# A change to a kernel

A Trainium2 kernel in Tile for eight cores. Each change is traced through the code before it is run; then its result is given, and at the end why.

## The inputs

From the reference program:

~~~python
kernel_name = 'mk_flamingo_gated_d2_seqx_r4_7fe27d'
~~~

The reference program's inputs, by name, type and shape, before any split over the cores:

~~~text
x: bfloat16 [32, 100, 256]
ctx_1024: bfloat16 [32, 361, 256]
g_xattn: bfloat16 [2]
g_ffn: bfloat16 [2]
L0_xattn_Q_weight: bfloat16 [256, 256]
L0_xattn_K_weight: bfloat16 [256, 256]
L0_xattn_V_weight: bfloat16 [256, 256]
L0_xattn_Q_A: bfloat16 [16, 256]
L0_xattn_Q_B: bfloat16 [256, 16]
L0_xattn_K_A: bfloat16 [16, 256]
L0_xattn_K_B: bfloat16 [256, 16]
L0_xattn_V_A: bfloat16 [16, 256]
L0_xattn_V_B: bfloat16 [256, 16]
L0_xattn_O_weight: bfloat16 [256, 256]
L0_ffn_gate_w: bfloat16 [8, 256]
L0_ffn_gate_b: bfloat16 [8]
L0_ffn_w1: bfloat16 [8, 1024, 256]
L0_ffn_b1: bfloat16 [8, 1024]
L0_ffn_w2: bfloat16 [8, 256, 1024]
L0_ffn_b2: bfloat16 [8, 256]
L1_ffn_w1: bfloat16 [1024, 256]
L1_ffn_b1: bfloat16 [1024]
L1_ffn_w2: bfloat16 [256, 1024]
L1_ffn_b2: bfloat16 [256]
L1_ffn_gamma: bfloat16 [256]
L1_ffn_beta: bfloat16 [256]
~~~

## The kernel

This version passes the check below. Parts that the changes do not touch are left out, as marked.

~~~python
from contextlib import ExitStack
from concourse import mybir
import concourse.bass as bass
ET = mybir.EngineType
ALU = mybir.AluOpType
AF = mybir.ActivationFunctionType
AX = mybir.AxisListType
BF = mybir.dt.bfloat16
F16 = mybir.dt.float16
F32 = mybir.dt.float32
I32 = mybir.dt.int32
U32 = mybir.dt.uint32
CORES = ("core_a", "core_b", "hbm")
GROUPS = [list(range(8))]
T = 100
NB = 4
NT = T * NB
D = 256
H = 1024
NE = 8
KS = [(0, 128), (128, 128), (256, 105)]
SK = 361
EPS = 1e-5
RND = 1536.0
def input_shard_spec():
    return {
        "x": (CORES, None, None),
        "ctx_1024": (CORES, None, None),
        "L0_ffn_w1": (CORES, None, None),
        "L0_ffn_w2": (CORES, None, None),
        "L1_ffn_w1": (CORES, None),
        "L1_ffn_w2": (None, CORES),
    }
def kernel(tc, ins, outs):
    nc = tc.nc
    V, S, G, PE = nc.vector, nc.scalar, nc.gpsimd, nc.tensor
    with tc.sbuf_pool(name="sb", bufs=1) as sb, tc.sbuf_pool(name="wk", bufs=4) as wk:
        early = ExitStack()
        late = ExitStack()
        ps1 = ExitStack()
        ea = early.enter_context(tc.sbuf_pool(name="ea", bufs=1))
        pT = ps1.enter_context(tc.psum_pool(name="pT", bufs=3))
        pM = ps1.enter_context(tc.psum_pool(name="pM", bufs=3))
        pA = ps1.enter_context(tc.psum_pool(name="pA", bufs=2))
        def tpsum(dt):
            n = 512 if dt == F32 else 1024
            return pT.tile([128, n], dt, name="tp", tag="tp")
        def mpsum():
            return pM.tile([128, 512], F32, name="mm", tag="mm")
        def apsum():
            return pA.tile([128, 512], F32, name="ac", tag="ac")
        order = ExitStack()
        order.enter_context(tc.manual_schedule(engines={ET.PE, ET.Pool, ET.DVE, ET.Activation}))
        onesb = sb.tile([128, 128], BF, name="onesb")
        V.memset(onesb[:], 1.0)
        idb = sb.tile([128, 128], BF, name="idb")
        G.affine_select(out=idb[:], in_=onesb[:], compare_op=ALU.is_equal, fill=0.0, base=0, pattern=[[1, 128]], channel_multiplier=-1)
        negh = sb.tile([128, 4], F32, name="negh")
        V.memset(negh[:], -0.5)
        onesf = sb.tile([128, 128], F32, name="onesf")
        V.memset(onesf[:], 1.0)
        cs = sb.tile([128, 33], F32, name="cs")
        V.memset(cs[:, 0:1], -200.0)
        xs = sb.tile([128, 2, 2 * NT], BF, name="xs")
        yTs = [sb.tile([128, 2, NT], BF, name=f"yT{i}") for i in range(3)]
        b1r = sb.tile([128, H], BF, name="b1r")
        hmT = [sb.tile([128, T], BF, name=f"hmT{i}") for i in range(3)]
        ld = nc.sync.dma_start
        xb = sb.tile([T, NB, D], BF, name="xb")
        w1n = ea.tile([128, 8, D], BF, name="w1n")
        w2n = ea.tile([128, 2, H], BF, name="w2n")
        w1s = ea.tile([128, D], BF, name="w1s")
        w2s = ea.tile([128, 2, 128], BF, name="w2s")
        cb = sb.tile([128, NB, 3, D], BF, name="cb")
        gts = sb.tile([128, 4], BF, name="gts")
        gw = sb.tile([8, D], BF, name="gw")
        gb = sb.tile([128, 8], BF, name="gb")
        b1n = sb.tile([8, H], BF, name="b1n")
        b2n = sb.tile([8, D], BF, name="b2n")
        gaB = sb.tile([128, D], BF, name="gaB")
        beB = sb.tile([128, D], BF, name="beB")
        b2B = sb.tile([128, D], BF, name="b2B")
        wqkvo, lA, lB, lBT = {}, {}, {}, {}
        for n in "QKV":
            lA[n] = ea.tile([128, D], BF, name="lA" + n)
            lBT[n] = ea.tile([128, D], BF, name="lBT" + n)
            V.memset(lA[n][:], 0.0)
            V.memset(lBT[n][:], 0.0)
        for n in "QKV":
            lB[n] = ea.tile([128, 2, 16], BF, name="lB" + n)
        def load_w(n):
            wqkvo[n] = ea.tile([128, 2, D], BF, name="w" + n)
            ld(out=wqkvo[n][:], in_=ins[f"L0_xattn_{n}_weight"].rearrange("(k p) e -> p k e", p=128))
        def load_lw(n):
            ld(out=lB[n][:], in_=ins[f"L0_xattn_{n}_B"].rearrange("(k p) r -> p k r", p=128))
            load_w(n)
            ld(out=lA[n][0:16, :], in_=ins[f"L0_xattn_{n}_A"][:, :])
# ... lines 98 to 110 left out
        for t_, n in ((b1n, "L0_ffn_b1"), (b2n, "L0_ffn_b2")):
# ... lines 112 to 114 left out
        for t_ in hmT:
            V.memset(t_[:], 0.0)
        ld(out=b1r[0:2, :], in_=ins["L1_ffn_b1"][:].partition_broadcast(2))
        for t_, n in ((gaB, "L1_ffn_gamma"), (beB, "L1_ffn_beta"), (b2B, "L1_ffn_b2")):
# ... lines 119 to 122 left out
        G.dma_start(out=cb[0:105, :, 2], in_=ins["ctx_1024"][:, 256:361].rearrange("b p e -> p b e"))
        for b in range(2, NB):
            G.dma_start(out=cb[:, b, 0:2], in_=ins["ctx_1024"][b, 0:256].rearrange("(k p) e -> p k e", p=128))
        def warm(n, pool=None):
            ps = (pool or apsum)()
            for _ in range(n):
                PE.matmul(ps[:, 0:128], onesb[:], onesb[:], start=True, stop=True)
        warm(24)
        wsend = ea.tile([128, 4, 1024], BF, name="wsend")
        wall = [sb.tile([128, 8, 1024], BF, name=f"wall{i}") for i in range(4)]
        asend = sb.tile([128, 2], F32, name="asend")
        aall = sb.tile([128, 8, 2], F32, name="aall")
        lsend = ea.tile([128, 512], BF, name="lsend")
        lw = sb.tile([128, 8, 512], BF, name="lw")
        mine = sb.tile([T, NB, D], BF, name="mine")
        coll = ExitStack()
        cc = coll.enter_context(tc.collective(replica_groups=GROUPS, shared_outs=[w[:] for w in wall] + [aall[:], lw[:]], sems=6))
        def send(dst, src, i):
            return cc.remote_dma_broadcast_einops(dst, src, remote_sem=cc.sems[i], repeat="R p f -> S p R f")
        xT = ea.tile([128, 2, NT], BF, name="xT")
        st = sb.tile([T, NB, 6], F32, name="bnst")
        mv0 = sb.tile([T, NB, 2], F32, name="mv0")
        r0 = sb.tile([T, NB], F32, name="r0")
        incs = [None] * 4
        def x_t(k):
            ps = tpsum(BF)
            for b in range(NB):
                PE.transpose(ps[:, b * T:(b + 1) * T], xb[:, b, k * 128:(k + 1) * 128], idb[0:T, 0:T])
            S.copy(xT[:, k], ps[:, 0:NT])
        def w1_part(half, cp):
            ps = tpsum(BF)
            for k in range(2):
                for i in range(4):
                    PE.transpose(ps[:, (k * 4 + i) * 128:(k * 4 + i + 1) * 128], w1n[:, half * 4 + i, k * 128:(k + 1) * 128], idb[:])
            cp(wsend[:, half], ps[:])
        def w2_part(dt_, cp):
            ps = tpsum(BF)
            for ht in range(8):
                PE.transpose(ps[:, ht * 128:(ht + 1) * 128], w2n[:, dt_, ht * 128:(ht + 1) * 128], idb[:])
            cp(wsend[:, 2 + dt_], ps[:])
        def send_w(i):
            incs[i] = send(wall[i][:], wsend[:, i], i)
        wc, lm = {}, {}
        def lora_t(n):
            ps = tpsum(BF)
            for k in range(2):
                PE.transpose(ps[0:16, k * 128:(k + 1) * 128], lB[n][:, k], idb[:])
            S.copy(lBT[n][0:16, :], ps[0:16, 0:256])
        def lora_m(n, add=True):
            lm[n] = mpsum()
            for k in range(2):
                if add:
                    PE.matmul(lm[n][:, k * 256:(k + 1) * 256], idb[:], wqkvo[n][:, k], start=True, stop=False)
                PE.matmul(lm[n][:, k * 256:(k + 1) * 256], lBT[n][:, k * 128:(k + 1) * 128], lA[n][:, :], start=not add, stop=True)
            wc[n] = ea.tile([128, 2, D], BF, name="wc" + n)
        rsB = ea.tile([128, 2, 128], BF, name="rsB")
        def lora_q():
            m = lm["Q"]
            rs = wk.tile([128, 2], F32, name="rs")
            for k in range(2):
                V.scalar_tensor_tensor(out=wc["Q"][:, k], in0=m[:, k * 256:(k + 1) * 256], scalar=1.0, in1=wqkvo["Q"][:, k], op0=ALU.mult, op1=ALU.add, accum_out=rs[:, k:k + 1])
            for k in range(2):
                V.tensor_scalar(rsB[:, k], onesb[:], rs[:, k:k + 1], -1.0 / D, ALU.mult, ALU.mult)
        def lora_kv(n):
            S.copy(wc[n][:].rearrange("p k e -> p (k e)"), lm[n][:])
        def prod(dst, l, r, extra=None):
            m = mpsum()
            for e in range(2):
                for f in range(2):
                    PE.matmul(m[:, e * 256:(e + 1) * 256], l[:, f, e * 128:(e + 1) * 128], r[:, f], start=(f == 0), stop=(f == 1 and extra is None))
                for f in range(2 if extra is not None else 0):
                    PE.matmul(m[:, e * 256:(e + 1) * 256], extra[:, f], r[:, f], start=False, stop=(f == 1))
            S.copy(dst[:].rearrange("p k e -> p (k e)"), m[:])
        cT = [ea.tile([128, 2, SK], BF, name=f"cT{b}") for b in range(NB)]
        def ctx_t(b, cp):
            ps = tpsum(BF)
            for e in range(2):
                for kt, (k0, kn) in enumerate(KS):
                    PE.transpose(ps[:, e * 512 + k0:e * 512 + k0 + kn], cb[0:kn, b, kt, e * 128:(e + 1) * 128], idb[0:kn, 0:kn])
            cp(cT[b][:], ps[:].rearrange("p (e k) -> p e k", e=2)[:, :, 0:SK])
        Mw = ea.tile([128, 2, D], BF, name="Mw")
        qm = ea.tile([128, 2, NT], BF, name="qm")
        r16 = sb.tile([T, NB], F32, name="r16")
        r16n = sb.tile([T, NB], F32, name="r16n")
        tg = sb.tile([128, 4], F32, name="tg")
        ss = sb.tile([T, NB], F32, name="ss")
        at = [ea.tile([T, SK], BF, name=f"at{b}") for b in range(NB)]
        sm = {}
        def qm_k(k, cp):
            m = mpsum()
            for e in range(2):
                PE.matmul(m[:, 0:NT], Mw[:, e, k * 128:(k + 1) * 128], xT[:, e], start=(e == 0), stop=(e == 1))
            cp(qm[:, k], m[:, 0:NT])
        def score(b):
            m = mpsum()
            for e in range(2):
                PE.matmul(m[0:T, 0:SK], qm[:, e, b * T:(b + 1) * T], cT[b][:, e], start=(e == 0), stop=(e == 1))
            mx = wk.tile([T, 1], F32, name="mx")
            V.tensor_reduce(mx[:], m[0:T, 0:SK], AX.X, ALU.max)
            V.tensor_tensor(mx[:], mx[:], r16n[:, b:b + 1], ALU.mult)
            S.activation(at[b][:], m[0:T, 0:SK], AF.Exp, bias=mx[:], scale=r16[:, b:b + 1], accum_out=ss[:, b:b + 1])
        def norm(b):
            sc = wk.tile([T, 1], F32, name="sc")
            V.reciprocal(sc[:], ss[:, b:b + 1])
            V.tensor_scalar(at[b][:], at[b][:], sc[:], tg[0:T, 0:1], ALU.mult, ALU.mult)
        def split(src, shape, name):
            hl = ea.tile([shape[0], 2] + shape[1:], BF, name=name)
            V.tensor_copy(hl[:, 0], src)
            V.tensor_tensor(hl[:, 1], src, hl[:, 0], ALU.subtract)
            return hl
        def gproj(l, r, name):
            m = mpsum()
            for f in range(2):
                for i in range(2):
                    for d in range(2):
                        PE.matmul(m[:, f * 8:(f + 1) * 8], l[:, d, f * 128:(f + 1) * 128], r[:, i, d], start=(i == 0 and d == 0), stop=(i == 1 and d == 1))
            return split(m[:, 0:16].rearrange("p (f e) -> p f e", f=2), [128, 2, 8], name)
# ... lines 240 to 255 left out
        G.tensor_scalar(r16[:], mv0[:, :, 1], float(D), D * EPS, ALU.mult, ALU.add)
        G.tensor_tensor(r16[:], r16[:], negh[0:T, :], ALU.pow)
        ctx_t(0, V.tensor_copy)
        ctx_t(1, V.tensor_copy)
        V.tensor_reduce(asend[:, 0:1], w1s[:], AX.X, ALU.add, apply_absolute_value=True)
        ctx_t(2, S.copy)
        S.activation(tg[:], gts[:], AF.Tanh)
        qm_k(0, S.copy)
        qm_k(1, V.tensor_copy)
        V.tensor_reduce(asend[:, 1:2], w2s[:].rearrange("p a b -> p (a b)"), AX.X, ALU.add, apply_absolute_value=True)
        ctx_t(3, S.copy)
        w1_part(0, V.tensor_copy)
        V.tensor_scalar(r16n[:], r16[:], -1.0, None, ALU.mult)
        lora_t("V")
        ps = tpsum(BF)
        for k in range(2):
            for f in range(2):
                PE.transpose(ps[:, (k * 2 + f) * 128:(k * 2 + f + 1) * 128], wqkvo["O"][:, f, k * 128:(k + 1) * 128], idb[:])
        woT = ea.tile([128, 2, D], BF, name="woT")
        S.copy(woT[:].rearrange("p k e -> p (k e)"), ps[:, 0:512])
        gwc = ea.tile([8, D], F32, name="gwc")
        gws = sb.tile([8, 1], F32, name="gws")
        gwh = ea.tile([8, 2, D], BF, name="gwh")
        gT = ea.tile([128, 2, 2, 8], BF, name="gT")
# ... lines 280 to 288 left out
        idh = sb.tile([128, 128], F16, name="idh")
        G.tensor_copy(idh[:], idb[:])
        triu = sb.tile([128, 128], BF, name="triu")
        G.affine_select(out=triu[:], in_=onesb[:], compare_op=ALU.is_gt, fill=0.0, base=0, pattern=[[1, 128]], channel_multiplier=-1)
        iot8 = sb.tile([128, 8], F32, name="iot8")
        G.iota(iot8[:], [[1, 8]], base=0, channel_multiplier=0, allow_small_or_imprecise_dtypes=True)
        iotp = sb.tile([128, NT], BF, name="iotp")
        G.iota(iotp[:], [[1, NT]], base=-200, channel_multiplier=0, allow_small_or_imprecise_dtypes=True)
        hold = sb.tile([1, 8], F32, name="hold")
        G.tensor_scalar(hold[:], gb[0:1, :], 1.0, None, ALU.mult)
# ... lines 299 to 302 left out
        G.tensor_copy(gwh[:, 0], gwc[:])
        G.tensor_tensor(gwh[:, 1], gwc[:], gwh[:, 0], ALU.subtract)
        x1 = sb.tile([T, NB, D], BF, name="x1")
        xc = ea.tile([T, NB, D], BF, name="xc")
        s1 = sb.tile([T, NB], F32, name="s1")
        q1 = sb.tile([T, NB], F32, name="q1")
        nm1 = sb.tile([T, NB], F32, name="nm1")
        aT, ac = {}, {}
        def attn_a(b):
            ps = tpsum(BF)
            for kt, (k0, kn) in enumerate(KS):
                PE.transpose(ps[0:kn, kt * T:(kt + 1) * T], at[b][:, k0:k0 + kn], idb[0:T, 0:T])
            aT[b] = wk.tile([128, 3, T], BF, name="aT")
            V.tensor_copy(aT[b][:, 0:2].rearrange("p a b -> p (a b)"), ps[:, 0:2 * T])
            V.tensor_copy(aT[b][0:105, 2], ps[0:105, 2 * T:3 * T])
        def attn_b(b):
            m = mpsum()
            for e in range(2):
                for kt, (k0, kn) in enumerate(KS):
                    PE.matmul(m[:, e * T:(e + 1) * T], cb[0:kn, b, kt, e * 128:(e + 1) * 128], aT[b][0:kn, kt], start=(kt == 0), stop=(kt == 2))
            ac[b] = wk.tile([128, 2, T], BF, name="ac_")
            S.copy(ac[b][:].rearrange("p a b -> p (a b)"), m[:, 0:2 * T])
        def att_l(b):
            n = 0
            for l, r in ((xT[:, :, b * T:(b + 1) * T], gT), (ac[b][:], ng)):
                for e in range(2):
                    PE.matmul(lgp[0:T, b * 16:(b + 1) * 16].rearrange("p (i e) -> p i e", i=2), l[:, e], r[:, :, e], start=(n == 0), stop=(n == 3))
                    n += 1
        attn_a(0)
        norm(2)
        warm(4)
        attn_a(1)
        attn_b(0)
        norm(3)
        w1_part(1, V.tensor_copy)
        send_w(1)
        ps = tpsum(BF)
        for i in range(2):
            for k in range(2):
                PE.transpose(ps[:, (i * 2 + k) * 8:(i * 2 + k + 1) * 8], gwh[:, i, k * 128:(k + 1) * 128], idb[0:8, 0:8])
        V.tensor_copy(gT[:].rearrange("p i k e -> p (i k e)"), ps[:, 0:32])
        Nw = ea.tile([128, 2, D], BF, name="Nw")
# ... lines 345 to 349 left out
        def attn_c(b):
            m = mpsum()
            for e in range(2):
                PE.matmul(m[0:T, 0:D], ac[b][:, e], Nw[:, e], start=(e == 0), stop=(e == 1))
            V.scalar_tensor_tensor(out=x1[:, b], in0=m[0:T, 0:D], scalar=1.0, in1=xb[:, b], op0=ALU.mult, op1=ALU.add, accum_out=s1[:, b:b + 1])
            V.tensor_scalar(nm1[:, b:b + 1], s1[:, b:b + 1], -1.0 / D, None, ALU.mult)
        def attn_q(b):
            jk = wk.tile([T, D], BF, name="jk", bufs=2)
            S.activation(jk[:], x1[:, b], AF.Square, bias=nm1[:, b:b + 1], accum_out=q1[:, b:b + 1])
        mab = sb.tile([128, 2], F32, name="mab")
        sw = sb.tile([128, 2], F32, name="sw")
        qk = sb.tile([128, 2], F32, name="qk")
        asum = sb.tile([128, 2], F32, name="asum")
        qw = ea.tile([128, 2, D], BF, name="qw")
        l1 = {}
        def l1_a():
            cc.wait_inc(cc.sems[4], inc_a, acquire=[aall[:]])
            V.tensor_reduce(asum[:], aall[:].rearrange("p r c -> p c r"), AX.X, ALU.add)
            l1["m"] = apsum()
            PE.matmul(l1["m"][:, 0:2], onesf[:], asum[:], start=True, stop=True)
        def l1_b1():
            V.tensor_scalar(mab[:], l1["m"][:, 0:2], 1.0 / (H * D), EPS, ALU.mult, ALU.max)
            V.reciprocal(sw[:], mab[:])
            V.tensor_scalar(qk[:], mab[:], tg[:, 3:4], None, ALU.mult)
        def l1_b2():
            V.tensor_scalar(qw[:, 0], w1s[:], sw[:, 0:1], 192.0, ALU.mult, ALU.add)
            V.tensor_scalar(qw[:, 1], w2s[:].rearrange("p a b -> p (a b)"), sw[:, 1:2], 192.0, ALU.mult, ALU.add)
            V.tensor_scalar(qw[:], qw[:], 191.0, 193.0, ALU.max, ALU.min)
        def l1_c():
            ps = pY.tile([128, 1024], BF, name="my", tag="my")
            for i in range(4):
                PE.transpose(ps[:, i * 128:(i + 1) * 128], qw[:, i // 2, (i % 2) * 128:(i % 2 + 1) * 128], idb[:])
            V.tensor_scalar(lsend[:], ps[:, 0:512], 192.0, None, ALU.subtract)
# ... lines 383 to 388 left out
        attn_q(0)
        warm(4)
        attn_c(1)
        w2_part(0, S.copy)
        send_w(2)
        attn_q(1)
        attn_b(3)
        attn_c(2)
        attn_q(2)
        warm(4)
        attn_c(3)
        attn_q(3)
        for b in range(NB):
            att_l(b)
        r1 = sb.tile([T, NB], F32, name="r1")
        lg = sb.tile([T, NB, 8], F32, name="lg")
        lg4 = lgp[0:T, 0:64].rearrange("p (b i e) -> p b i e", b=NB, i=2)
        m8 = sb.tile([T, NB, 8], F32, name="m8")
        i8 = sb.tile([T, NB, 8], U32, name="i8")
        tg1 = sb.tile([128, 1], F32, name="tg1")
        Gm = sb.tile([128, NB, 2, D], BF, name="Gm")
        def gate_a(lo, hi):
            G.tensor_scalar(r1[:, lo:hi], q1[:, lo:hi], D * EPS, None, ALU.add)
            G.tensor_tensor(r1[:, lo:hi], r1[:, lo:hi], negh[0:T, lo:hi], ALU.pow)
            V.tensor_copy(lg[:, lo:hi], lg4[:, lo:hi, 1])
            V.tensor_tensor(lg[:, lo:hi], lg[:, lo:hi], lg4[:, lo:hi, 0], ALU.add)
        def gate_b(lo, hi):
            V.tensor_tensor(lg[:, lo:hi], lg[:, lo:hi], r1[:, lo:hi].unsqueeze(2).to_broadcast([T, hi - lo, 8]), ALU.mult)
            V.tensor_tensor(lg[:, lo:hi], lg[:, lo:hi], gb[0:T].unsqueeze(1).to_broadcast([T, hi - lo, 8]), ALU.add)
            for b in range(lo, hi):
                V.max(out=m8[:, b], in_=lg[:, b])
            for b in range(lo, hi):
                V.max_index(out=i8[:, b], in_max=m8[:, b], in_values=lg[:, b])
        gm = {}
        def gmat(b):
            m = gm[b] = mpsum()
            for d in range(2):
                for kt, (k0, kn) in enumerate(KS):
                    PE.matmul(m[:, d * 256:(d + 1) * 256], cb[0:kn, b, kt, d * 128:(d + 1) * 128], cb[0:kn, b, kt], start=(kt == 0), stop=(kt == 2))
        def gmat_e(b):
            S.activation(Gm[:, b].rearrange("p a b -> p (a b)"), gm[b][:], AF.Copy, scale=tg1[:])
        V.tensor_scalar(tg1[:], tg[:, 1:2], 16.0 / T, None, ALU.mult)
        gate_a(0, 3)
        gate_a(3, 4)
        gate_b(0, 3)
        def xc_(b):
            S.activation(xc[:, b], x1[:, b], AF.Identity, bias=nm1[:, b:b + 1])
        gmat(0)
        gmat_e(0)
        xc_(0)
        gmat(1)
        gmat_e(1)
        xc_(1)
        psw = tpsum(BF)
        for ht in range(8):
            PE.transpose(psw[:, ht * 128:(ht + 1) * 128], w2n[:, 1, ht * 128:(ht + 1) * 128], idb[:])
        gmat(2)
        b1T = sb.tile([128, 10, 8], F32, name="b1T")
        psb = tpsum(BF)
        for h in range(10):
            src = b1n[:, h * 128:(h + 1) * 128] if h < 8 else b2n[:, (h - 8) * 128:(h - 7) * 128]
            PE.transpose(psb[:, h * 8:(h + 1) * 8], src, idb[0:8, 0:8])
        gate_b(3, 4)
        ex = sb.tile([T, NB, 8], F32, name="ex")
        i2 = sb.tile([T, NB, 2], F32, name="i2")
        es = sb.tile([T, NB], F32, name="es")
        w_ = sb.tile([T, NB], F32, name="w_")
        p1 = sb.tile([T, NB], F32, name="p1")
        oh = sb.tile([T, NE, NB], BF, name="oh")
        t1 = sb.tile([T, NE, NB], F32, name="t1")
        reg = sb.tile([1, 16], I32, name="reg")
        nn = sb.tile([1, 8], F32, name="nn")
        pos = sb.tile([T, NB], F32, name="pos")
        V.tensor_tensor(ex[:], m8[:], m8[:, :, 0:1].to_broadcast([T, NB, 8]), ALU.subtract)
        V.tensor_copy(i2[:], i8[:, :, 0:2])
        V.scalar_tensor_tensor(out=es[:], in0=ex[:, :, 1], scalar=-87.3, in1=i2[:, :, 1], op0=ALU.is_gt, op1=ALU.mult)
        V.tensor_tensor(es[:], es[:], i2[:, :, 0], ALU.max)
        V.tensor_tensor(oh[:], es[:].unsqueeze(1).to_broadcast([T, NE, NB]), iot8[0:T].unsqueeze(2).to_broadcast([T, NE, NB]), ALU.is_equal)
        S.activation(ex[:], ex[:], AF.Exp)
        pc = apsum()
        PE.matmul(pc[:, 0:32], onesb[0:T, :], oh[:].rearrange("p e b -> p (e b)"), start=True, stop=True)
        PE.matmul(pc[0:T, 32:64], triu[0:T, 0:T], oh[:].rearrange("p e b -> p (e b)"), start=True, stop=True)
        S.copy(wsend[:, 3], psw[:])
        send_w(3)
        gmat(3)
        xc_(2)
        xc_(3)
        S.copy(b1T[:].rearrange("p k e -> p (k e)"), psb[:, 0:80])
        gmat_e(2)
        gd = sb.tile([1, 2], F32, name="gd")
# ... lines 479 to 492 left out
        V.scalar_tensor_tensor(out=p1[:], in0=p1[:], scalar=16.0, in1=r1[:], op0=ALU.mult, op1=ALU.mult)
        V.tensor_scalar(reg[:, 8:16], c4, 200.0, None, ALU.add)
        V.tensor_tensor(w_[:], w_[:], p1[:], ALU.mult)
        Pw = ea.tile([T, NB, NT], BF, name="Pw")
        Pm = sb.tile([T, NB, NT], BF, name="Pm")
        for b in range(NB):
            V.tensor_scalar(Pw[:, b], iotp[0:T], pos[:, b:b + 1], w_[:, b:b + 1], ALU.is_equal, ALU.mult)
        _, nreg = nc.values_load_multi_w_load_instructions(reg[0:1, 0:8], engines=(ET.PE, ET.Activation, ET.DVE), min_val=1, max_val=NT, skip_runtime_bounds_check_because="token counts of one core, clamped to at least 1")
        _, oreg = nc.values_load_multi_w_load_instructions(reg[0:1, 8:16], engines=(ET.DVE, ET.Pool), min_val=0, max_val=NT, skip_runtime_bounds_check_because="a prefix sum of token counts of one core")
        shr = {}
        def shapes(e):
            for nm, eng in (("pe", PE), ("act", S), ("dve", V)):
                h = eng.shape_register(e)
                eng.move_shape([h], [[(1, nreg[e])]])
                shr[nm, e] = h
# ... lines 508 to 522 left out
        for t_ in yTs[1:]:
# ... lines 524 to 526 left out
        b2t = sb.tile([T, D], F32, name="b2t")
        PT = sb.tile([T, NB, NT], BF, name="PT")
        yc = sb.tile([128, 2, 2 * NT], BF, name="yc")
        xe, hT, my = {}, {}, {}
        def dispatch(e):
            if not e:
                xe[e] = xs
                return
            xe[e] = wk.tile([128, 2, NT], BF, name="xe", tag="xe")
            V.tensor_copy(xe[e][:], xs[:, :, bass.ds(oreg[e], NT)])
        def up_down(e, downs):
            pieces = [(d, half, i) for d in downs for half in range(2) for i in range(4)]
            if e < NE:
                hT[e] = wk.tile([128, 8, NT], BF, name="hT", tag="hT", bufs=3)
            for ht in range(8):
                half, i = divmod(ht, 4)
                if e < NE:
                    m = pH.tile([128, 512], F32, name="mh", tag="mh")
# ... lines 545 to 551 left out
                for d, half, i in pieces[ht * len(pieces) // 8:(ht + 1) * len(pieces) // 8]:
                    yT = yTs[d % 3]
                    if not i:
                        my[d] = pY.tile([128, 512], F32, name="my", tag="my")
# ... lines 556 to 558 left out
                    if i < 3:
                        continue
                    if half:
                        V.tensor_scalar(yT[:, 1].shape_from_register(shr["dve", d]), my[d][:, 0:NT].shape_from_register(shr["dve", d]), b1T[:, 9, d:d + 1], None, ALU.add)
                    else:
                        S.activation(yT[:, 0].shape_from_register(shr["act", d]), my[d][:, 0:NT].shape_from_register(shr["act", d]), AF.Identity, bias=b1T[:, 8, d:d + 1])
                    if d == NE - 1:
                        V.tensor_copy(yc[:, half, bass.ds(oreg[d], NT)], yT[:, half])
                    elif half:
                        G.tensor_copy(yc[:, :, bass.ds(oreg[d], NT)], yT[:])
        def wpsum():
            return pW.tile([128, 512], F32, name="wm", tag="wm")
        def perm_t(p):
            ps = pY.tile([128, 1024], BF, name="my", tag="my")
            for b in range(NB):
                PE.transpose(ps[0:T, b * T:(b + 1) * T], Pm[:, b, p * T:(p + 1) * T], idb[0:T, 0:T])
            V.tensor_copy(PT[:, p], ps[0:T, 0:NT])
        dispatch(0)
        dispatch(1)
        for e in range(NE):
            up_down(e, [[], [], [0], [1, 2]][e] if e < 4 else [e - 1])
            if e < 2:
                (l1_c if e else l1_b2)()
                inc_l = send(lw[:], lsend[:], 5) if e else None
            elif e < 4:
                V.tensor_scalar(Pm[:, e], iotp[0:T], pos[:, e:e + 1], None, ALU.is_equal)
# ... lines 585 to 589 left out
        up_down(NE, [NE - 1])
        warm(12, wpsum)
        G.tensor_scalar(gaB[:], gaB[:], 16.0, None, ALU.mult)
        G.tensor_scalar(b2t[:], b2B[0:T], tg[0:T, 3:4], None, ALU.mult)
        cc.wait_inc(cc.sems[5], inc_l, acquire=[lw[:]])
        coll.close()
        ps2.close()
        early.close()
        la = late.enter_context(tc.sbuf_pool(name="la", bufs=1, reuse_waits="tile"))
        every = [la.tile([T, 8, D], BF, name=f"every{b}") for b in range(NB)]
        cc = coll.enter_context(tc.collective(replica_groups=GROUPS, shared_outs=[e[:] for e in every], sems=4))
        pT = late.enter_context(tc.psum_pool(name="pT3", bufs=3))
        pM = late.enter_context(tc.psum_pool(name="pM3", bufs=2))
        pU = late.enter_context(tc.psum_pool(name="pU3", bufs=2))
        pW = late.enter_context(tc.psum_pool(name="pW3", bufs=1))
        ysb = la.tile([T, NB, D], BF, name="ysb")
        for k in range(2):
            ps = tpsum(BF)
            for p in range(NB):
                PE.transpose(ps[0:T, p * 128:(p + 1) * 128], yc[:, k, p * T:(p + 1) * T], idb[:])
            (V.tensor_copy if k else S.copy)(ysb[:, :, k * 128:(k + 1) * 128], ps[0:T, 0:512].rearrange("t (p d) -> t p d", p=NB))
            warm(6, wpsum)
        x2 = la.tile([T, NB, D], BF, name="x2")
        x2c = la.tile([T, NB, D], BF, name="x2c")
        x3 = la.tile([T, NB, D], F32, name="x3")
        x3b = la.tile([T, NB, D], F32, name="x3b")
        stt = {n: sb.tile([T, NB], F32, name=n) for n in ("s2", "nm2", "q2_", "r2", "s3", "nm3", "q3", "r3")}
        def col(n, b):
            return stt[n][:, b:b + 1]
        def rstd(r, q, b):
            G.tensor_scalar(col(r, b), col(q, b), D * EPS, None, ALU.add)
            G.tensor_tensor(col(r, b), col(r, b), negh[0:T, 0:1], ALU.pow)
        def chain(b):
            t = {}
            def x2_mm():
                t["m"] = mpsum()
                for p in range(NB):
                    PE.matmul(t["m"][0:T, 0:D], PT[:, p, b * T:(b + 1) * T], ysb[:, p], start=(p == 0), stop=(p == 3))
            def x2_res():
                V.scalar_tensor_tensor(out=x2[:, b], in0=t["m"][0:T, 0:D], scalar=tg[0:T, 2:3], in1=x1[:, b], op0=ALU.mult, op1=ALU.add, accum_out=col("s2", b))
                V.tensor_scalar(col("nm2", b), col("s2", b), -1.0 / D, None, ALU.mult)
                V.tensor_scalar(x2c[:, b], x2[:, b], col("nm2", b), None, ALU.add)
            def x2_tr():
                t["p"] = tpsum(BF)
                for k in range(2):
                    PE.transpose(t["p"][:, k * T:(k + 1) * T], x2c[:, b, k * 128:(k + 1) * 128], idb[0:T, 0:T])
            def x2_sq():
                jk = wk.tile([T, D], BF, name="jk", bufs=2)
                S.activation(jk[:], x2c[:, b], AF.Square, accum_out=col("q2_", b))
            def x2_cp():
                t["x2T"] = la.tile([128, 2, T], BF, name="x2T", bufs=3)
                S.copy(t["x2T"][:].rearrange("p k t -> p (k t)"), t["p"][:, 0:2 * T])
            def x2_rs():
                rstd("r2", "q2_", b)
            def x3_mm():
                t["m"] = mpsum()
                for k in range(2):
                    PE.matmul(t["m"][0:T, 0:D], t["x2T"][:, k], Gm[:, b, k], start=(k == 0), stop=(k == 1))
            def x3_res():
                V.scalar_tensor_tensor(out=x3[:, b], in0=t["m"][0:T, 0:D], scalar=col("r2", b), in1=x2[:, b], op0=ALU.mult, op1=ALU.add, accum_out=col("s3", b))
                V.tensor_scalar(col("nm3", b), col("s3", b), -1.0 / D, None, ALU.mult)
            def x3_sq():
                jk = wk.tile([T, D], BF, name="jk", bufs=2)
                S.activation(jk[:], x3[:, b], AF.Square, bias=col("nm3", b), accum_out=col("q3", b))
            def x3_c():
                t["h"] = la.tile([T, D], F32, name="h", bufs=3)
                S.activation(t["h"][:], x3[:, b], AF.Identity, bias=col("nm3", b))
            def x3_h():
                G.tensor_tensor(t["h"][:], t["h"][:], gaB[0:T], ALU.mult)
            def x3_rs():
                rstd("r3", "q3", b)
            def ln_q():
                h = t["h"]
                V.scalar_tensor_tensor(out=h[:], in0=h[:], scalar=col("r3", b), in1=beB[0:T], op0=ALU.mult, op1=ALU.add)
                am = t["am"] = wk.tile([T, 4], F32, name="am")
                V.tensor_reduce(am[:, 0:1], h[:], AX.X, ALU.max, apply_absolute_value=True)
                V.tensor_scalar(am[:, 0:1], am[:, 0:1], EPS, 1.0 / 127, ALU.max, ALU.mult)
                V.reciprocal(am[:, 1:2], am[:, 0:1])
                t["q"] = la.tile([T, D], F16, name="q", bufs=3)
                V.tensor_scalar(t["q"][:], h[:], am[:, 1:2], RND, ALU.mult, ALU.add)
                t["hm"] = wk.tile([T, 2], BF, name="hm")
# ... lines 671 to 673 left out
                G.tensor_tensor(am[:, 2:3], am[:, 0:1], mab[0:T, 0:1], ALU.mult)
            def q_tr():
                t["p"] = tpsum(F16)
                for k in range(2):
                    PE.transpose(t["p"][:, k * T:(k + 1) * T], t["q"][:, k * 128:(k + 1) * 128], idh[0:T, 0:T])
                t["p2"] = tpsum(BF)
                PE.transpose(t["p2"][0:2, 0:T], t["hm"][:], idb[0:T, 0:T])
            def q_cp():
                t["qT"] = la.tile([128, 2, T], BF, name="qT", bufs=3)
                V.tensor_scalar(t["qT"][:].rearrange("p a b -> p (a b)"), t["p"][:, 0:2 * T], RND, None, ALU.subtract)
            def hm_cp():
                S.copy(hmT[b % 3][0:2, :], t["p2"][0:2, 0:T])
            def up():
                t["m"] = []
                for hf in range(2):
                    m = pU.tile([128, 512], F32, name="up", tag="up")
                    for k in range(2):
                        PE.matmul(m[0:T, :], t["qT"][:, k], lw[:, hf * 4:(hf + 1) * 4, k * 128:(k + 1) * 128], start=(k == 0), stop=False)
                    PE.matmul(m[0:T, :], hmT[b % 3][:], b1r[:, hf * 512:(hf + 1) * 512], start=False, stop=True)
                    t["m"].append(m)
                t["g"] = la.tile([T, H], BF, name="g", bufs=3)
            def gelu(hf):
                def f():
                    S.activation(t["g"][:, hf * 512:(hf + 1) * 512], t["m"][hf][0:T, :], AF.Gelu, scale=t["am"][:, 2:3])
                return f
            parts = 2 if b == NB - 1 else 1
            w = H // parts
            def g_max(i):
                def f():
                    if not i:
                        t["bm"] = wk.tile([T, 4], F32, name="bm")
                    V.tensor_reduce(t["bm"][:, i:i + 1], t["g"][:, i * w:(i + 1) * w], AX.X, ALU.max, apply_absolute_value=True)
                return f
            def g_sc():
                bm = t["bm"]
                if parts == 2:
                    V.tensor_tensor(bm[:, 0:1], bm[:, 0:1], bm[:, 1:2], ALU.max)
                V.tensor_scalar(bm[:, 0:1], bm[:, 0:1], EPS, 1.0 / 127, ALU.max, ALU.mult)
                V.reciprocal(bm[:, 2:3], bm[:, 0:1])
                G.tensor_tensor(bm[:, 3:4], bm[:, 0:1], qk[0:T, 1:2], ALU.mult)
                t["q2"] = la.tile([T, H], F16, name="q2", bufs=3)
                t["g2T"] = la.tile([128, 8, T], BF, name="g2T", bufs=3)
                G.tensor_tensor(x3b[:, b], b2t[:], x3[:, b], ALU.add)
            def g_q(i):
                def f():
                    V.tensor_scalar(t["q2"][:, i * w:(i + 1) * w], t["g"][:, i * w:(i + 1) * w], t["bm"][:, 2:3], RND, ALU.mult, ALU.add)
                return f
            def hs(i):
                return range(i * 8 // parts, (i + 1) * 8 // parts)
            def g_tr(i):
                def f():
                    t["p", i] = tpsum(F16)
                    for j, h_ in enumerate(hs(i)):
                        PE.transpose(t["p", i][:, j * T:(j + 1) * T], t["q2"][:, h_ * 128:(h_ + 1) * 128], idh[0:T, 0:T])
                return f
            def g_cp(i):
                def f():
                    S.activation(t["g2T"][:, hs(i)[0]:hs(i)[-1] + 1].rearrange("p a b -> p (a b)"), t["p", i][:, 0:len(hs(i)) * T], AF.Copy, bias=-RND)
                return f
            def down(i):
                def f():
                    if not i:
                        t["m"] = mpsum()
                    for h_ in hs(i):
                        PE.matmul(t["m"][0:T, 0:D], t["g2T"][:, h_], lw[:, h_, 256:512], start=(h_ == 0), stop=(h_ == 7))
                return f
            def out():
                V.scalar_tensor_tensor(out=mine[:, b], in0=t["m"][0:T, 0:D], scalar=t["bm"][:, 3:4], in1=x3b[:, b], op0=ALU.mult, op1=ALU.add)
            def give():
                inc = send(every[b][:], mine[:, b], b)
                cc.wait_inc(cc.sems[b], inc, acquire=[every[b][:]])
                ld(out=outs[0].rearrange("(r b) t d -> b t r d", b=NB)[b], in_=every[b][:])
            c = [("PE", .55, x2_mm, "M", 1, 1), ("V", .95, x2_res), ("S", .45, x2_sq), ("PE", .15, x2_tr, "T", 1, 1), ("S", .25, x2_cp), ("G", .75, x2_rs),
                 ("PE", .3, x3_mm, "M", 1, 1), ("V", .6, x3_res), ("S", .4, x3_c), ("S", .5, x3_sq), ("G", .65, x3_h), ("G", .75, x3_rs),
                 ("V", 1.75, ln_q), ("PE", .5, q_tr, "T", 2, 2), ("V", .25, q_cp), ("S", .25, hm_cp), ("PE", 1.4, up, "U", 2, 3 if parts == 2 else 2), ("S", .6, gelu(0))]
            if parts == 2:
                c += [("V", .6, g_max(0)), ("S", .6, gelu(1)), ("V", .6, g_max(1)), ("V", .45, g_sc), ("V", .25, g_q(0)), ("PE", .25, g_tr(0), "T", 1, 2), ("V", .25, g_q(1)),
                      ("S", .45, g_cp(0)), ("PE", .25, g_tr(1), "T", 1, 1), ("S", .45, g_cp(1)), ("PE", .45, down(0), "M", 1, 2), ("PE", .45, down(1))]
            else:
                c += [("S", .6, gelu(1)), ("V", 1.2, g_max(0)), ("V", .4, g_sc), ("V", .45, g_q(0)), ("PE", .45, g_tr(0), "T", 1, 1), ("S", .8, g_cp(0)), ("PE", .9, down(0), "M", 1, 1)]
            return c + [("V", .45, out), ("G", .1, give)]
        banks = {"M": 2, "T": 3, "U": 2}
        busy = {"PE": [], "V": [], "S": [], "G": []}
        held = []
        plan = []
        def place(steps, least):
            now, at_ = 0.0, []
            for i, (eng, dur, *_) in enumerate(steps):
                now = max(now, least.get(i, 0.0))
                for lo, hi in sorted(busy[eng]):
                    if now + dur <= lo:
                        break
                    now = max(now, hi)
                at_.append((now, now + dur))
                now += dur + 0.12
            return at_
        for b in range(NB):
            steps, least = chain(b), {}
            while True:
                at_ = place(steps, least)
                for i, (_, _, _, *use) in enumerate(steps):
                    if not use:
                        continue
                    bank, n, k = use
                    lo, hi = at_[i][0], at_[i + k][1]
                    clash = [h for h in held if h[0] == bank and h[2] < hi and lo < h[3]]
                    if sum(h[1] for h in clash) + n > banks[bank]:
                        least[i] = min(h[3] for h in clash)
                        break
                else:
                    break
            for (eng, _, step, *use), t_, i in zip(steps, at_, range(len(steps))):
                busy[eng].append(t_)
                plan.append((t_[0], len(plan), step))
                if use:
                    held.append((use[0], use[1], t_[0], at_[i + use[2]][1]))
        spans = sorted(busy["PE"])
        for (_, lo), (hi, _) in zip(spans, spans[1:]):
            if hi - lo > 0.3:
                plan.append((lo, len(plan), lambda n=int((hi - lo) * 6): warm(n, wpsum)))
        for _, _, step in sorted(plan, key=lambda p: p[:2]):
            step()
        coll.close()
        order.close()
        late.close()
~~~

## The check

Each version is built for the chip and then run in the instruction-level simulator with its race detector on. The run must end, and the outputs must be finite and agree with the reference within bounds. A version can fail by a data race, a semaphore race, a deadlock, NaN or inf, wrong values, a read of memory that it has not written, or a refusal by the build. The simulator fills memory that was never written with NaN and refuses most reads of bytes that still belong to an earlier tile. Tile gives a tile its slot at its first write; tiles of one tag take their slots in the order in which the code first writes them, while other ready work may be reordered; a deadlock over slots is found when the kernel is built.

## Change 1, to the kernel above

~~~diff
--- before.py
+++ after.py
@@ -55,6 +55,11 @@
         V.memset(onesb[:], 1.0)
         idb = sb.tile([128, 128], BF, name="idb")
         G.affine_select(out=idb[:], in_=onesb[:], compare_op=ALU.is_equal, fill=0.0, base=0, pattern=[[1, 128]], channel_multiplier=-1)
+        cen = sb.tile([128, 2, D + 1], BF, name="cen")
+        V.memset(cen[:, :, 0:D], -1.0 / D)
+        V.memset(cen[:, :, D:D + 1], 1.0 / D)
+        for k in range(2):
+            G.affine_select(out=cen[:, k, k * 128:(k + 1) * 128], in_=cen[:, k, k * 128:(k + 1) * 128], compare_op=ALU.not_equal, fill=1.0 - 1.0 / D, base=0, pattern=[[1, 128]], channel_multiplier=-1)
         negh = sb.tile([128, 4], F32, name="negh")
         V.memset(negh[:], -0.5)
         onesf = sb.tile([128, 128], F32, name="onesf")
@@ -303,7 +308,7 @@
         G.tensor_copy(gwh[:, 0], gwc[:])
         G.tensor_tensor(gwh[:, 1], gwc[:], gwh[:, 0], ALU.subtract)
         x1 = sb.tile([T, NB, D], BF, name="x1")
-        xc = ea.tile([T, NB, D], BF, name="xc")
+        xc = sb.tile([T, NB, D + 1], BF, name="xc")
         s1 = sb.tile([T, NB], F32, name="s1")
         q1 = sb.tile([T, NB], F32, name="q1")
         nm1 = sb.tile([T, NB], F32, name="nm1")
@@ -428,11 +433,12 @@
         def gmat_e(b):
             S.activation(Gm[:, b].rearrange("p a b -> p (a b)"), gm[b][:], AF.Copy, scale=tg1[:])
         V.tensor_scalar(tg1[:], tg[:, 1:2], 16.0 / T, None, ALU.mult)
+        G.tensor_scalar(xc[:, :, D], nm1[:], -1.0, None, ALU.mult)
         gate_a(0, 3)
         gate_a(3, 4)
         gate_b(0, 3)
         def xc_(b):
-            S.activation(xc[:, b], x1[:, b], AF.Identity, bias=nm1[:, b:b + 1])
+            S.activation(xc[:, b, 0:D], x1[:, b], AF.Identity, bias=nm1[:, b:b + 1])
         gmat(0)
         gmat_e(0)
         xc_(0)
@@ -602,18 +608,26 @@
         pM = late.enter_context(tc.psum_pool(name="pM3", bufs=2))
         pU = late.enter_context(tc.psum_pool(name="pU3", bufs=2))
         pW = late.enter_context(tc.psum_pool(name="pW3", bufs=1))
-        ysb = la.tile([T, NB, D], BF, name="ysb")
-        for k in range(2):
-            ps = tpsum(BF)
-            for p in range(NB):
-                PE.transpose(ps[0:T, p * 128:(p + 1) * 128], yc[:, k, p * T:(p + 1) * T], idb[:])
-            (V.tensor_copy if k else S.copy)(ysb[:, :, k * 128:(k + 1) * 128], ps[0:T, 0:512].rearrange("t (p d) -> t p d", p=NB))
-            warm(6, wpsum)
+        ysb = la.tile([T, NB, D + 1], BF, name="ysb")
+        psm = tpsum(F32)
+        for hf in range(2):
+            ps = tpsum(F32)
+            for p in (2 * hf, 2 * hf + 1):
+                for k in range(2):
+                    PE.matmul(ps[0:T, (p % 2) * D:(p % 2 + 1) * D], yc[:, k, p * T:(p + 1) * T], cen[:, k, 0:D], start=(k == 0), stop=(k == 1))
+            if hf:
+                V.tensor_scalar(ysb[:, 2:4, 0:D], ps[0:T, 0:2 * D].rearrange("t (p d) -> t p d", p=2), tg[0:T, 2:3], None, ALU.mult)
+            else:
+                S.activation(ysb[:, 0:2, 0:D], ps[0:T, 0:2 * D].rearrange("t (p d) -> t p d", p=2), AF.Copy, scale=tg[0:T, 2:3])
+        for p in range(NB):
+            for k in range(2):
+                PE.matmul(psm[0:T, p:p + 1], yc[:, k, p * T:(p + 1) * T], cen[:, k, D:D + 1], start=(k == 0), stop=(k == 1))
+        V.tensor_scalar(ysb[:, :, D], psm[0:T, 0:NB], tg[0:T, 2:3], None, ALU.mult)
+        warm(6, wpsum)
         x2 = la.tile([T, NB, D], BF, name="x2")
-        x2c = la.tile([T, NB, D], BF, name="x2c")
         x3 = la.tile([T, NB, D], F32, name="x3")
         x3b = la.tile([T, NB, D], F32, name="x3b")
-        stt = {n: sb.tile([T, NB], F32, name=n) for n in ("s2", "nm2", "q2_", "r2", "s3", "nm3", "q3", "r3")}
+        stt = {n: sb.tile([T, NB], F32, name=n) for n in ("m2", "q2_", "r2", "s3", "nm3", "q3", "r3")}
         def col(n, b):
             return stt[n][:, b:b + 1]
         def rstd(r, q, b):
@@ -623,19 +637,20 @@
             t = {}
             def x2_mm():
                 t["m"] = mpsum()
+                PE.matmul(t["m"][0:T, 0:D + 1], idb[0:T, 0:T], xc[:, b], start=True, stop=False)
                 for p in range(NB):
-                    PE.matmul(t["m"][0:T, 0:D], PT[:, p, b * T:(b + 1) * T], ysb[:, p], start=(p == 0), stop=(p == 3))
-            def x2_res():
-                V.scalar_tensor_tensor(out=x2[:, b], in0=t["m"][0:T, 0:D], scalar=tg[0:T, 2:3], in1=x1[:, b], op0=ALU.mult, op1=ALU.add, accum_out=col("s2", b))
-                V.tensor_scalar(col("nm2", b), col("s2", b), -1.0 / D, None, ALU.mult)
-                V.tensor_scalar(x2c[:, b], x2[:, b], col("nm2", b), None, ALU.add)
+                    PE.matmul(t["m"][0:T, 0:D + 1], PT[:, p, b * T:(b + 1) * T], ysb[:, p], start=False, stop=(p == 3))
+            def x2_ev():
+                S.copy(x2[:, b], t["m"][0:T, 0:D])
+            def x2_m():
+                V.tensor_copy(col("m2", b), t["m"][0:T, D:D + 1])
             def x2_tr():
                 t["p"] = tpsum(BF)
                 for k in range(2):
-                    PE.transpose(t["p"][:, k * T:(k + 1) * T], x2c[:, b, k * 128:(k + 1) * 128], idb[0:T, 0:T])
+                    PE.transpose(t["p"][:, k * T:(k + 1) * T], x2[:, b, k * 128:(k + 1) * 128], idb[0:T, 0:T])
             def x2_sq():
                 jk = wk.tile([T, D], BF, name="jk", bufs=2)
-                S.activation(jk[:], x2c[:, b], AF.Square, accum_out=col("q2_", b))
+                S.activation(jk[:], x2[:, b], AF.Square, accum_out=col("q2_", b))
             def x2_cp():
                 t["x2T"] = la.tile([128, 2, T], BF, name="x2T", bufs=3)
                 S.copy(t["x2T"][:].rearrange("p k t -> p (k t)"), t["p"][:, 0:2 * T])
@@ -696,7 +711,7 @@
                 def f():
                     S.activation(t["g"][:, hf * 512:(hf + 1) * 512], t["m"][hf][0:T, :], AF.Gelu, scale=t["am"][:, 2:3])
                 return f
-            parts = 2 if b == NB - 1 else 1
+            parts = 2
             w = H // parts
             def g_max(i):
                 def f():
@@ -704,16 +719,16 @@
                         t["bm"] = wk.tile([T, 4], F32, name="bm")
                     V.tensor_reduce(t["bm"][:, i:i + 1], t["g"][:, i * w:(i + 1) * w], AX.X, ALU.max, apply_absolute_value=True)
                 return f
+            def x3_b():
+                V.scalar_tensor_tensor(out=x3b[:, b], in0=x3[:, b], scalar=col("m2", b), in1=b2t[:], op0=ALU.add, op1=ALU.add)
             def g_sc():
                 bm = t["bm"]
-                if parts == 2:
-                    V.tensor_tensor(bm[:, 0:1], bm[:, 0:1], bm[:, 1:2], ALU.max)
+                V.tensor_tensor(bm[:, 0:1], bm[:, 0:1], bm[:, 1:2], ALU.max)
                 V.tensor_scalar(bm[:, 0:1], bm[:, 0:1], EPS, 1.0 / 127, ALU.max, ALU.mult)
                 V.reciprocal(bm[:, 2:3], bm[:, 0:1])
                 G.tensor_tensor(bm[:, 3:4], bm[:, 0:1], qk[0:T, 1:2], ALU.mult)
                 t["q2"] = la.tile([T, H], F16, name="q2", bufs=3)
                 t["g2T"] = la.tile([128, 8, T], BF, name="g2T", bufs=3)
-                G.tensor_tensor(x3b[:, b], b2t[:], x3[:, b], ALU.add)
             def g_q(i):
                 def f():
                     V.tensor_scalar(t["q2"][:, i * w:(i + 1) * w], t["g"][:, i * w:(i + 1) * w], t["bm"][:, 2:3], RND, ALU.mult, ALU.add)
@@ -743,50 +758,92 @@
                 inc = send(every[b][:], mine[:, b], b)
                 cc.wait_inc(cc.sems[b], inc, acquire=[every[b][:]])
                 ld(out=outs[0].rearrange("(r b) t d -> b t r d", b=NB)[b], in_=every[b][:])
-            c = [("PE", .55, x2_mm, "M", 1, 1), ("V", .95, x2_res), ("S", .45, x2_sq), ("PE", .15, x2_tr, "T", 1, 1), ("S", .25, x2_cp), ("G", .75, x2_rs),
-                 ("PE", .3, x3_mm, "M", 1, 1), ("V", .6, x3_res), ("S", .4, x3_c), ("S", .5, x3_sq), ("G", .65, x3_h), ("G", .75, x3_rs),
-                 ("V", 1.75, ln_q), ("PE", .5, q_tr, "T", 2, 2), ("V", .25, q_cp), ("S", .25, hm_cp), ("PE", 1.4, up, "U", 2, 3 if parts == 2 else 2), ("S", .6, gelu(0))]
-            if parts == 2:
-                c += [("V", .6, g_max(0)), ("S", .6, gelu(1)), ("V", .6, g_max(1)), ("V", .45, g_sc), ("V", .25, g_q(0)), ("PE", .25, g_tr(0), "T", 1, 2), ("V", .25, g_q(1)),
-                      ("S", .45, g_cp(0)), ("PE", .25, g_tr(1), "T", 1, 1), ("S", .45, g_cp(1)), ("PE", .45, down(0), "M", 1, 2), ("PE", .45, down(1))]
-            else:
-                c += [("S", .6, gelu(1)), ("V", 1.2, g_max(0)), ("V", .4, g_sc), ("V", .45, g_q(0)), ("PE", .45, g_tr(0), "T", 1, 1), ("S", .8, g_cp(0)), ("PE", .9, down(0), "M", 1, 1)]
-            return c + [("V", .45, out), ("G", .1, give)]
+            return {
+                "x2_mm": ("PE", .66, x2_mm, (), ("M", 1, "x2_ev", "x2_m")),
+                "x2_ev": ("S", .42, x2_ev, ("x2_mm",)),
+                "x2_m": ("V", .07, x2_m, ("x2_mm",)),
+                "x2_tr": ("PE", .13, x2_tr, ("x2_ev",), ("T", 1, "x2_cp")),
+                "x2_cp": ("S", .22, x2_cp, ("x2_tr",)),
+                "x2_sq": ("S", .4, x2_sq, ("x2_ev",)),
+                "x2_rs": ("G", .78, x2_rs, ("x2_sq",)),
+                "x3_mm": ("PE", .27, x3_mm, ("x2_cp",), ("M", 1, "x3_res")),
+                "x3_res": ("V", .6, x3_res, ("x3_mm", "x2_rs")),
+                "x3_sq": ("S", .5, x3_sq, ("x3_res",)),
+                "x3_c": ("S", .4, x3_c, ("x3_res",)),
+                "x3_rs": ("G", .78, x3_rs, ("x3_sq",)),
+                "x3_h": ("G", .63, x3_h, ("x3_c",)),
+                "ln_q": ("V", 1.65, ln_q, ("x3_h", "x3_rs")),
+                "q_tr": ("PE", .5, q_tr, ("ln_q",), ("T", 2, "hm_cp", "q_cp")),
+                "q_cp": ("V", .17, q_cp, ("q_tr",)),
+                "hm_cp": ("S", .14, hm_cp, ("q_tr",)),
+                "up": ("PE", 1.6, up, ("q_cp", "hm_cp"), ("U", 2, "gelu1")),
+                "gelu0": ("S", .58, gelu(0), ("up",)),
+                "max0": ("V", .61, g_max(0), ("gelu0",)),
+                "gelu1": ("S", .58, gelu(1), ("gelu0",)),
+                "max1": ("V", .61, g_max(1), ("gelu1", "max0")),
+                "g_sc": ("V", .6, g_sc, ("max1",)),
+                "q0": ("V", .27, g_q(0), ("g_sc",)),
+                "tr0": ("PE", .27, g_tr(0), ("q0",), ("T", 1, "cp0")),
+                "q1": ("V", .27, g_q(1), ("q0",)),
+                "cp0": ("S", .39, g_cp(0), ("tr0",)),
+                "tr1": ("PE", .27, g_tr(1), ("q1",), ("T", 1, "cp1")),
+                "cp1": ("S", .39, g_cp(1), ("tr1",)),
+                "x3_b": ("V", .4, x3_b, ("x3_res", "x2_m")),
+                "down0": ("PE", .55, down(0), ("cp0",), ("M", 1, "out")),
+                "down1": ("PE", .55, down(1), ("cp1", "down0")),
+                "out": ("V", .4, out, ("down1", "x3_b")),
+                "give": ("G", .1, give, ("out",)),
+            }
         banks = {"M": 2, "T": 3, "U": 2}
-        busy = {"PE": [], "V": [], "S": [], "G": []}
-        held = []
-        plan = []
-        def place(steps, least):
-            now, at_ = 0.0, []
-            for i, (eng, dur, *_) in enumerate(steps):
-                now = max(now, least.get(i, 0.0))
-                for lo, hi in sorted(busy[eng]):
-                    if now + dur <= lo:
-                        break
-                    now = max(now, hi)
-                at_.append((now, now + dur))
-                now += dur + 0.12
-            return at_
-        for b in range(NB):
-            steps, least = chain(b), {}
-            while True:
-                at_ = place(steps, least)
-                for i, (_, _, _, *use) in enumerate(steps):
-                    if not use:
+        lag = {("PE", "V"): .1, ("PE", "S"): .1, ("S", "V"): .25, ("S", "PE"): .1, ("V", "S"): .2, ("V", "PE"): .15, ("V", "G"): .28, ("S", "G"): .25, ("G", "V"): .1, ("V", "V"): .13, ("S", "S"): .05}
+        todo = {(b, n): st for b in range(NB) for n, st in chain(b).items()}
+        rank = {}
+        def urgency(k):
+            if k not in rank:
+                b, n = k
+                after = [(b, o) for bb, o in todo_all if bb == b and n in todo_all[b, o][3]]
+                rank[k] = todo_all[k][1] + max([urgency(o) + lag.get((todo_all[k][0], todo_all[o][0]), .1) for o in after], default=0.0)
+            return rank[k]
+        todo_all = dict(todo)
+        free = {"PE": 0.0, "V": 0.0, "S": 0.0, "G": 0.0}
+        ends, held, plan = {}, [], []
+        busy = {"PE": []}
+        def freed(h):
+            return max(ends.get(x, 1e9) for x in h[2])
+        while todo:
+            best = None
+            for (b, n), (eng, dur, _, deps, *use) in todo.items():
+                if any((b, d) not in ends for d in deps):
+                    continue
+                at_ = max([ends[b, d] + lag.get((todo_all[b, d][0], eng), .1) for d in deps], default=0.0)
+                at_ = max(at_, free[eng])
+                if use:
+                    bank, cnt, *last = use[0]
+                    mine_ = [h for h in held if h[0] == bank]
+                    frees = sorted(freed(h) for h in mine_ for _ in range(h[1]))
+                    over = len(frees) + cnt - banks[bank]
+                    if over > 0:
+                        at_ = max(at_, frees[over - 1] + .1)
+                    if at_ > 1e8:
                         continue
-                    bank, n, k = use
-                    lo, hi = at_[i][0], at_[i + k][1]
-                    clash = [h for h in held if h[0] == bank and h[2] < hi and lo < h[3]]
-                    if sum(h[1] for h in clash) + n > banks[bank]:
-                        least[i] = min(h[3] for h in clash)
-                        break
-                else:
-                    break
-            for (eng, _, step, *use), t_, i in zip(steps, at_, range(len(steps))):
-                busy[eng].append(t_)
-                plan.append((t_[0], len(plan), step))
-                if use:
-                    held.append((use[0], use[1], t_[0], at_[i + use[2]][1]))
+                key = (at_ + 1.0 * b)
+                if best is None or key < best[0]:
+                    best = (key, at_, b, n)
+            _, at_, b, n = best
+            eng, dur, step, deps, *use = todo.pop((b, n))
+            if use:
+                bank, cnt, *last = use[0]
+                keep, drop = [], sum(h[1] for h in held if h[0] == bank) + cnt - banks[bank]
+                for h in sorted(held, key=freed):
+                    if h[0] == bank and drop > 0:
+                        drop -= h[1]
+                    else:
+                        keep.append(h)
+                held[:] = keep + [(bank, cnt, [(b, x) for x in last])]
+            ends[b, n] = free[eng] = at_ + dur
+            plan.append((at_, len(plan), step))
+            if eng == "PE":
+                busy["PE"].append((at_, at_ + dur))
         spans = sorted(busy["PE"])
         for (_, lo), (hi, _) in zip(spans, spans[1:]):
             if hi - lo > 0.3:
~~~

### Trace

1. Diff, in order.
 - `cen` [128,2,257] bf16 in `sb`: two memsets on V, two `affine_select` on G.
 - `xc` moves from `ea` to `sb` with 257 columns. G writes column 256 from `nm1`; `xc_` writes 0:D.
 - `ysb` gets 257 columns. The transposes become matmuls of `yc` with `cen` into three F32 tiles of tag `tp`, evacuated with scale `tg[:,2:3]`.
 - `x2c`, `s2` and `nm2` go; `m2` comes.
 - `x2_mm` gains an identity matmul of `xc`; `x2_ev` (S) and `x2_m` (V) replace `x2_res`.
 - `parts = 2` for every b; `x3b` moves from G to `x3_b` on V.
 - `chain` returns a dependency dict, and a greedy placer replaces `place`.

2. Is `cen` the centring matrix? `not_equal` keeps -1/256 off the diagonal and fills 255/256 where the column equals the partition. Block k covers columns 128k to 128k+127. Both values are exact in bf16. Column 256 holds 1/256, so summed over k it gives the mean. All bytes are written before any read, and Tile orders V before G.

3. Algebra. `xc` holds x1 minus its mean, and column D holds `-nm1`, the mean. `ysb` is tg·(y minus its mean), with tg·mean in column D. The PSUM result is therefore centred x2 with mean m2 in column 256. `x3` lacks that mean; the later norm subtracts `nm3`, so a shift per row does not matter. `x3_b` restores it as `x3 + m2 + b2t`. The old x3_mm also used centred x2. The values agree up to bf16 rounding.

4. First writers of `xc`. All four `attn_c` calls have written `nm1` before the G line, and `xc_(0..3)` fills the rest. The identity matmul reads it after `early.close()`, where the old `ea` tile's pool is already closed; the move to `sb` covers that. The gather reading `xc` is left out; a column slice of 0:256 remains valid.

5. PSUM shapes. 257 fp32 is 1028 bytes, inside one 2 KiB bank. In `x2_mm` one start is followed by four accumulations over the same columns, K=100. In `psm`, columns 0 to 3 each finish (k=0, k=1) before the next start. The Trainium skill's PSUM page says a start clears bits over the bank but not data, so finished columns survive. The `ps` halves close likewise. Tag `tp` has 3 slots for `ps`, `ps`, `psm`; `x2_tr` takes one after its evacuation. Pools: 3+2+2+1 = 8 banks.

6. Operands. `AF.Copy` with a per-partition scale appears in `gmat_e` as well, and the ScalarE page allows a per-partition scale. G touches only SBUF. DVE inputs all start at partition 0.

7. S reads columns 0:256 and V column 256 of one bank: a collision? The PSUM page warns that even two reads collide. It is one tile, and Tile serializes two engines on one bank within a tensor. Closed.

8. `t["m"]` is shared. If `x3_mm` were emitted before `x2_m`, `x2_m` would read an unwritten column 256. `x2_m` depends only on `x2_mm`, and `x3_mm` only on `x2_cp`; no dependency orders the pair. The placer must be run, with key = start + b.

9. b=0: x2_mm PE 0–.66, x2_ev S .76–1.18, x2_m V .76–.83, x2_cp 1.63, x3_mm 1.95. Safe.
 b=1: x2_mm at 2.22; x3_res(0) V 2.76–3.36, x3_b(0) 3.49–3.89, x2_m(1) 3.89, x3_mm(1) 5.65. Safe.

10. b=2: x2_mm at 3.46. Its x2_m has key 6.22, but ln_q(0) has 5.82 and takes V 5.82–7.47. x2_m(2) keeps losing to q_cp(0), x3_res(1), max0(0) and others. x2_cp(2) is at 11.85. x2_mm(3) went in at 10.27, so bank M holds x2_mm(2) and x2_mm(3), both unresolved, and x3_mm(2) is skipped by `at_ > 1e8`. down0(0) is skipped too. After ln_q(1) (13.95–15.60) and q_cp(1), x2_m(2) lands at 16.52. down0(0) takes the slot at 18.27, out(0) ends 19.97, x3_mm(2) starts 20.07. Safe.

11. b=3: x2_ev at 19.58, x2_cp at 20.57. M holds x2_mm(3) and x3_mm(2). x3_res(2) frees the latter at 23.45; down0(1), key 24.55, beats x3_mm(3), key 26.55, and starts 23.55. out(1) ends 25.25. Then x2_m(3) has key 28.25 against x3_mm(3) at 25.35, key 28.35. x2_m(3) starts 25.25, x3_mm(3) 25.35. The order holds by a small margin, and the plan is deterministic Python.

12. Other shared names: `t["p"]` passes from x2_tr to q_tr through dependencies; `t["m"]` of `up` follows x3_res through ln_q; `down` follows gelu1; `bm` comes from max0, and `q2`, `g2T` from g_sc. Each dependent starts after its producer ends, so the sort by start keeps them in order.

13. Slot deadlock? x2_mm(3) at 10.27 follows x3_res(1) (8.39–8.99), which frees one M slot while x2_mm(2) stays live until 16.52. Tile allocates from free slots, so x3_mm(1)'s slot serves. T reaches at most 3: q_tr needs 2 and starts after the required releases. The `bufs=3` tags (`x2T`, `h`, `q`, `qT`, `g`, `q2`, `g2T`): for b=3 x2_cp is at 20.57 while x2T(0) was last read at 1.95, and the others trail similarly. `best` is never None in the trips run, since x2_ev and x2_m need no bank.

14. Space, printed tiles per partition: `sb` about 123,384 bytes including `cen` 1,028 and `xc` 2,056; `wk` about 30,832; `la` about 52,776. The late total is 206,992 of about 212,800; early, with `ea` about 50,600, roughly 204,900. Growth is about 1 KiB in each phase. Left-out tiles appear small. No overflow shows.

15. `give`: placement emits give(0) at 20.25 and give(1) at 25.53. Every core runs the same plan, and send, wait and load keep their text and semaphore b.

16. Weighing: the riskiest access is `x2_m` reading `t["m"]` beside `x3_mm`. The M-bank accounting and `key = (at_ + 1.0 * b)` leave x2_m first in all four batches. The remaining doubts are space and rounding, both small. The forecast is a pass.

Verdict before the run: it passes the check (chance of passing: 83 in 100).

### Result

The version passed the check.

## Why change 1 passed

A near version deadlocked:

~~~text
concourse.bass_interp.DeadlockException: Deadlock detected!
Tile mm_1691 (needed by I-1692, InstMatmult from kernel.py::752) is waiting for a slot of tag 'mm' (without tag= or offset=, a tile's tag is its name) of pool 'pM3' (bufs=2); all of that tag's slots are held by mm_1542, mm_1626.
If the tiles on a line above must be live at the same time, raise bufs= for their tag or give some of them another tag.
Core 0, ins I-1693, InstMatmult from kernel.py::752 deadlocked waiting for instruction I-1692, InstMatmult from kernel.py::752 to start in instruction I-1693
[cut]
~~~

From that version to this one (the hunks that bear on the fault; 2 others are left out):

~~~diff
--- before.py
+++ after.py
@@ -759,5 +760,5 @@
                 ld(out=outs[0].rearrange("(r b) t d -> b t r d", b=NB)[b], in_=every[b][:])
             return {
-                "x2_mm": ("PE", .66, x2_mm, (), ("M", 1, "x2_ev")),
+                "x2_mm": ("PE", .66, x2_mm, (), ("M", 1, "x2_ev", "x2_m")),
                 "x2_ev": ("S", .42, x2_ev, ("x2_mm",)),
                 "x2_m": ("V", .07, x2_m, ("x2_mm",)),
@@ -808,4 +809,6 @@
         ends, held, plan = {}, [], []
         busy = {"PE": []}
+        def freed(h):
+            return max(ends.get(x, 1e9) for x in h[2])
         while todo:
             best = None
@@ -816,7 +819,7 @@
                 at_ = max(at_, free[eng])
                 if use:
-                    bank, cnt, last = use[0]
+                    bank, cnt, *last = use[0]
                     mine_ = [h for h in held if h[0] == bank]
-                    frees = sorted(ends.get(h[2], 1e9) for h in mine_ for _ in range(h[1]))
+                    frees = sorted(freed(h) for h in mine_ for _ in range(h[1]))
                     over = len(frees) + cnt - banks[bank]
                     if over > 0:
@@ -830,12 +833,12 @@
             eng, dur, step, deps, *use = todo.pop((b, n))
             if use:
-                bank, cnt, last = use[0]
+                bank, cnt, *last = use[0]
                 keep, drop = [], sum(h[1] for h in held if h[0] == bank) + cnt - banks[bank]
-                for h in sorted(held, key=lambda h: ends.get(h[2], 1e9)):
+                for h in sorted(held, key=freed):
                     if h[0] == bank and drop > 0:
                         drop -= h[1]
                     else:
                         keep.append(h)
-                held[:] = keep + [(bank, cnt, (b, last))]
+                held[:] = keep + [(bank, cnt, [(b, x) for x in last])]
             ends[b, n] = free[eng] = at_ + dur
             plan.append((at_, len(plan), step))
~~~

The place most likely to break is the two-slot tag `mm` of `pM3`. An `x2_mm` tile has two readers on different engines: `x2_ev` on S takes columns 0:D and `x2_m` on V takes column D. Its slot is free only after both. The passing code says so with `("M", 1, "x2_ev", "x2_m")`, and `freed` takes the later end through `max(ends.get(x, 1e9) for x in h[2])`. An unplaced `x2_m` therefore counts as 1e9, and the planner skips any step that would need that slot.

The near version listed `x2_ev` alone, so it planned a third `mm` tile while a holder still awaited `x2_m`. Counted from its diff headers, kernel.py::752 is the matmul of `down`: its tile mm_1691 waits while mm_1542 and mm_1626 hold both slots. Replaying the printed planner with `x2_ev` as the only release puts `out` of b=0 ahead of `x2_m` of b=2 on V. The `x2_mm` tiles of b=2 and b=3 then hold both slots while `down0` of b=0 needs one. The message does not name the steps.

In the passing plan, `down0` of b=0 is held back until `x2_m` of b=2 is placed at 16.52, and starts at 18.27. The rule comes from the message: a tile waits until a slot of its tag is released. The release condition comes from the code.

On a chip. No chip run of this version is shown, and a pass in the simulator leaves that open.

The trace in hindsight. The forecast was right. Step 10 decided it: it found the third M request refused while `x2_m` of b=2 and b=3 were unplaced, and granted once `x2_m` of b=2 was placed. A recount gives the same values through step 10: `ln_q(0)` 5.82–7.47, `x2_mm(3)` at 10.27, `x2_cp(2)` at 11.85, `x2_m(2)` at 16.52. Step 4 left the gather unseen, and step 14 rested on left-out tiles that "appear small". Step 13 only asserted that the other `bufs=3` tags "trail similarly". The pass settles space, slots and rounding for this check.

To carry over. When a hand-written planner places steps against a limited tile tag, check that each tile's release covers every reader on every engine, either listed itself or a dependency of a listed one, and that an unplaced reader blocks reuse of the slot.
